# A change to a kernel

A Trainium2 kernel in raw Bass. Each change is traced through the code before it is run; then its result is given, and at the end why.

## The inputs

The reference program's inputs, by name, type and shape:

~~~text
L0_attn_x: float32 [4, 2048, 256]
L0_attn_qkv_w: float32 [768, 256]
L0_attn_qkv_b: float32 [768]
L0_attn_proj_w: float32 [256, 256]
L0_attn_proj_b: float32 [256]
L0_attn_projection_matrix: float32 [64, 16]
L0_ffn_ln_gamma: float32 [256]
L0_ffn_ln_beta: float32 [256]
L0_ffn_mu: float32 [256, 16, 16]
L0_ffn_scale: float32 [1]
L0_ffn_w1: float32 [16, 256, 64]
L0_ffn_b1: float32 [16, 64]
L0_ffn_w2: float32 [16, 64, 256]
L0_ffn_b2: float32 [16, 256]
L1_attn_Wq: float32 [256, 256]
L1_attn_Wk: float32 [256, 256]
L1_attn_Wv: float32 [256, 256]
L1_attn_Wo: float32 [256, 256]
L1_ffn_router_w: float32 [32, 256]
L1_ffn_expert_weights: float32 [32, 256, 256]
~~~

## The kernel

This version passes the check below. Parts that the changes do not touch are left out, as marked.

~~~python
import concourse.bass as bass
from concourse import mybir
from contextlib import ExitStack
import numpy as np
fp32 = mybir.dt.float32
bf16 = mybir.dt.bfloat16
ALU = mybir.AluOpType
ACT = mybir.ActivationFunctionType
AX = mybir.AxisListType.X
ds = bass.ds
B, N, D = 4, 2048, 256
P = 128
TPB = N // P
NT = B * TPB
H, HD = 16, 16
M = 64
DC = D // P
VW = 32
G = H // 4
E0, S0, HID = 16, 16, 64
NS = E0 * S0
# ... lines 22 to 25 left out
class Memory:
    def __init__(self, nc, ctx, stage):
        self.nc, self.ctx, self.stage, self.sems = nc, ctx, stage, []
    def sb(self, name, shape, dt=fp32):
        return self.ctx.enter_context(self.nc.sbuf_tensor(f"{self.stage}_{name}", shape, dt))
    def ps(self, name, shape, dt=fp32):
        return self.ctx.enter_context(self.nc.psum_tensor(f"{self.stage}_{name}", shape, dt))
    def sem(self, name):
        self.sems.append(self.ctx.enter_context(self.nc.semaphore(f"{self.stage}_{name}")))
        return self.sems[-1]
    def clear(self):
        with self.nc.Block() as block:
            @block.gpsimd
            def _(pool):
                for s in self.sems:
                    pool.sem_clear(s)
def in_pairs(eng, front, back):
    front(0, 0)
    front(1, 1)
    back(0, 0)
    with eng.Fori(1, TPB // 4) as q:
        front(q * 2, 0)
        back(q * 2 - 1, 1)
        front(q * 2 + 1, 1)
        back(q * 2, 0)
# ... lines 51 to 57 stand in the diff
    dve.drain()
    v.tensor_scalar(mean, mean, 0.5, None, ALU.mult)
    v.tensor_tensor(t1, t1, t1, ALU.mult)
    v.tensor_scalar(var, var, 1.0 / D, None, ALU.mult)
    dve.drain()
    v.tensor_scalar(t1, t1, 0.25, None, ALU.mult)
    dve.drain()
    v.tensor_tensor(var, var, t1, ALU.add)
    dve.drain()
    for r in range(rounds):
        v.tensor_scalar(ve, var, LN_EPS, None, ALU.add).then_inc(ve_ready, 1)
        dve.wait_ge(root_ready, before + r + 1)
        v.reciprocal(t1, t2)
        dve.drain()
        v.tensor_tensor(t2, t1, t1, ALU.mult)
        dve.drain()
        v.tensor_tensor(t2, t2, ve, ALU.mult)
        dve.drain()
        v.tensor_scalar(t2, t2, -0.5, 1.5, ALU.mult, ALU.add)
        dve.drain()
        if r == 0:
            v.tensor_tensor(rstd, t1, t2, ALU.mult)
            dve.drain()
            if rounds == 2:
                v.tensor_tensor(t1, rstd, rstd, ALU.mult)
                dve.drain()
                v.tensor_tensor(var, var, t1, ALU.mult)
                dve.drain()
        else:
            v.tensor_tensor(t1, t1, t2, ALU.mult)
            dve.drain()
            v.tensor_tensor(rstd, rstd, t1, ALU.mult)
def finish_rstd(nc, mem, keep, st, tiles, rounds):
    scratch = {n: mem.sb(f"ln_{n}", [P, tiles]) for n in ("t1", "t2", "ve", "var")}
    ve_ready, root_ready = mem.sem("ve_ready"), mem.sem("root_ready")
    with nc.Block() as block:
        @block.vector
        def _(dve):
            newton_rstd(nc, dve, keep["mean"][:, 0:tiles], keep["rstd"][:, 0:tiles], st[:, 0:tiles, :], scratch,
                        ve_ready, root_ready, 0, rounds)
        @block.scalar
        def _(act):
            for r in range(rounds):
                act.wait_ge(ve_ready, r + 1)
                nc.scalar.activation(scratch["t2"][:, :], scratch["ve"][:, :], ACT.Sqrt).then_inc(root_ready, 1)
def load_and_constants(nc, mem, io, keep, st):
    X = keep["X"]
# ... lines 105 to 108 left out
    x_loaded = mem.sem("x_loaded")
    made = mem.sem("made")
    mu_loaded, rows_loaded, ss_ready, sumd, root_ready = (mem.sem(n) for n in ("mu_loaded", "rows_loaded", "ss_ready", "sumd", "root_ready"))
    xv = io["x"].rearrange("b (t p) d -> b p t d", p=P)
    with nc.Block() as block:
# ... lines 114 to 117 left out
        def _(act):
# ... lines 119 to 121 left out
            act.dma_start(keep["scol"][:, :], io["scale"].partition_broadcast(P)).then_inc(rows_loaded, 16)
            act.wait_ge(ss_ready, 2)
            nc.scalar.activation(sq[:, 0, :], ty[:, :], ACT.Sqrt).then_inc(root_ready, 1)
# ... lines 125 to 140 left out
        def _(dve):
# ... lines 142 to 147 left out
            dve.wait_ge(root_ready, 1)
# ... lines 149 to 166 left out
def linear_attention(nc, mem, io, keep, st):
    X, mean, rstd, ident = keep["X"], keep["mean"], keep["rstd"], keep["ident"]
    W = mem.sb("qkv_w", [P, DC, 3 * D])
# ... lines 170 to 187 left out
    ln = {n: mem.sb(f"ln_{n}", [P, TPB]) for n in ("t1", "t2", "ve", "var")}
    w_sem = mem.sem("weights")
    fm_sem = mem.sem("fm_loaded")
    fm_zero = mem.sem("fm_zero")
# ... lines 192 to 240 left out
        return by_act, sum((u[0] in BY_ACT) == by_act for u in q_units[:n + 1])
# ... lines 242 to 251 left out
    with ExitStack() as sub:
# ... lines 253 to 257 left out
        x_in, ve_ready, root_ready, zeroed, rc_ready, widened = (m.sem(n) for n in ("x_in", "ve_ready", "root_ready", "zeroed", "rc_ready", "widened"))
# ... lines 259 to 267 left out
        def _(sp):
# ... lines 269 to 272 left out
            for g, blocks in enumerate(BLOCKS):
                rows = keep["xg"][g].rearrange("(q n p) d -> q p n d", n=blocks // 4, p=P)
# ... lines 275 to 278 left out
        def _(dve):
# ... lines 280 to 282 left out
            def functions(b):
# ... lines 284 to 309 left out
                def build_kv():
                    dve.wait_ge(kv_turned, b + 1)
                    for g in range(2):
                        rows = slice(g * M, (g + 1) * M)
# ... lines 314 to 318 left out
                def empty(unit):
                    kind, x, h = unit
# ... lines 321 to 387 left out
        def _(act):
            sc = nc.scalar
            act.sem_inc(q_by_act, 1)
            def functions(b):
                def empty_k(n):
                    qd, kind, c = n // 8, n % 8 // 2, n % 2
# ... lines 394 to 401 left out
                def empty_q(unit):
                    kind, x, h = unit
# ... lines 404 to 456 left out
        def _(pool):
            with pool.Fori(0, B) as b:
                for s in range(TPB):
# ... lines 460 to 464 left out
                    nc.gpsimd.tensor_tensor(X[:, ds(b * TPB + s, 1), :], X[:, ds(b * TPB + s, 1), :], pb[:, :].unsqueeze(1), ALU.add).then_inc(xb_done, 1)
        @block.tensor
        def _(pe):
            mm = nc.tensor.matmul
            def functions(b):
# ... lines 470 to 477 left out
                def make_k(n):
                    qd, kind, c = n // 8, n % 8 // 2, n % 2
# ... lines 480 to 498 left out
                def exponents(s):
# ... lines 500 to 503 left out
                    for c in range(DC):
                        for r in range(2):
                            rows = slice(64 * r, 64 * r + 64)
# ... lines 507 to 520 left out
                def make_q(unit, more):
                    kind, x, h = unit
# ... lines 523 to 545 left out
                    else:
                        pe.wait_ge(q_by_dve, b * QD + q_emptied(("N", x, 1))[1] + 1)
# ... lines 548 to 595 left out
def soft_mixture(nc, mem, io, keep, st):
    X, mean, rstd, ident = keep["X"], keep["mean"], keep["rstd"], keep["ident"]
    mu, ones, gam, bet, scol = keep["mu"], keep["ones"], keep["gam"], keep["bet"], keep["scol"]
    QT, PB = TPB // 4, TPB // 2
    NP = E0 // 2
# ... lines 601 to 607 stand in the diff
    xT = [mem.sb(f"xT{u}", [P, DC, 2 * P]) for u in range(3)]
    cm, mrow, ccol = mem.sb("cm", [P, NS]), mem.sb("mrow", [P, NS]), mem.sb("ccol", [P, 2])
    nrm = [mem.sb(f"nrm{u}", [P, TPB]) for u in range(2)]
    Ed = [mem.sb(f"Ed{u}", [P, 4, NS]) for u in range(2)]
    si, siT, rsi = mem.sb("si", [P, 2, D]), mem.sb("siT", [P, DC, NS]), mem.sb("rsi", [P, 2])
    cmq, dg = Ed[0], siT[:, 0, :].rearrange("p (h q) -> p h q", h=2)
    Hs, Hp = mem.sb("Hs", [P, NP, S0]), mem.sb("Hp", [P, NP, 2 * S0])
    SO = mem.sb("SO", [P, 2, D])
    C = [mem.sb(f"C{u}", [P, 2, NS]) for u in range(3)]
    rs, rr = mem.sb("rs", [P, NT]), mem.sb("rr", [P, NT])
    UNITS = [("A", 0, i) for i in range(PB)]
    AHEAD = 2
    for b in range(B):
        if b + 1 < B:
            UNITS += [("A", b + 1, i) for i in range(AHEAD)]
        for i in range(PB):
            if b + 1 < B and AHEAD + i < PB:
                UNITS.append(("A", b + 1, AHEAD + i))
            UNITS.append(("C", b, i))
    NU, LAST_C = len(UNITS), ("C", B - 1, 0)
# ... lines 628 to 633 stand in the diff
    XN_AT = {}
    for w, (lo, hi) in enumerate(((EARLY, 3 * PB), (3 * PB, 4 * PB))):
# ... lines 636 to 638 left out
    with ExitStack() as sub:
        m = Memory(nc, sub, "sm")
        (loads, ve_ready, root_ready, xn_ready, squared, ss_ready, ss_root, rn_ready, t_done, t_out, p_done, l_out, cm_ready, cm_turned,
         dg_ready, mr_ready, sub_done, ed_ready, ed_used, si_ready, si_turned, siT_ready, h_done, hs_ready, hp_ready, so_done, so_ready,
         c_ready, x_ready) = (m.sem(n) for n in (
             "loads", "ve_ready", "root_ready", "xn_ready", "squared", "ss_ready", "ss_root", "rn_ready", "t_done", "t_out", "p_done",
             "l_out", "cm_ready", "cm_turned", "dg_ready", "mr_ready", "sub_done", "ed_ready", "ed_used", "si_ready", "si_turned",
             "siT_ready", "h_done", "hs_ready", "hp_ready", "so_done", "so_ready", "c_ready", "x_ready"))
        pT = [m.ps(f"pT{u}", [P, DC, 2 * P]) for u in range(2)]
        pL = [m.ps(f"pL{u}", [P, 2, NS]) for u in range(2)]
        pA = [m.ps(f"pA{h}", [P, 512]) for h in range(2)]
# ... lines 650 to 656 stand in the diff
                             (w1[:, 1, :, :], io["w1"][:, P:D, :].rearrange("e p h -> p e h")),
                             (w2[0:HID, :, :], io["w2"].rearrange("(k a) h d -> a h k d", a=2)[0]),
# ... lines 659 to 661 left out
                with nc.allow_non_contiguous_dma(reason="a bias as columns, once"):
                    sp.dma_start(dst, src).then_inc(loads, 16)
# ... lines 664 to 680 stand in the diff
                b, p, n = PARTS[k]
                sl = slice(b * TPB + 2 * n * p, b * TPB + 2 * n * (p + 1))
                dve.wait_ge(squared, b * PB + n * (p + 1))
# ... lines 684 to 696 left out
            def maxima(b, q):
                dve.wait_ge(l_out, b * PB + 2 * q + 2)
# ... lines 699 to 703 left out
            def add(b, i):
                t = b * TPB + 2 * i
                dve.wait_ge(p_done, UNITS.index(("C", b, i)) + 1)
                v.reciprocal(rr[:, t:t + 2], rs[:, t:t + 2])
                dve.drain()
                for u in range(2):
                    last = v.scalar_tensor_tensor(X[:, t + u:t + u + 1, :], pL[UNITS.index(("C", b, i)) % 2][:, u:u + 1, :], rr[:, t + u:t + u + 1],
                                                  X[:, t + u:t + u + 1, :], ALU.mult, ALU.add)
                last.then_inc(x_ready, 1)
                dve.drain()
# ... lines 714 to 721 stand in the diff
                normalise(2 * p)
# ... lines 723 to 725 left out
            normalise(PB)
            norm(PB // 2 - 1)
# ... lines 728 to 734 left out
            for b in range(B):
# ... lines 736 to 740 left out
                def minus_maximum(q):
                    if b or q >= 2:
                        dve.wait_ge(ed_used, b * QT + q - 1)
                    v.tensor_tensor(Ed[q % 2][:, :, :], L[b % 2][:, q * 4:q * 4 + 4, :],
                                    mrow[:, :].unsqueeze(1).broadcast_to([P, 4, NS]), ALU.subtract).then_inc(sub_done, 1)
# ... lines 746 to 762 left out
                dve.wait_ge(ed_used, b * QT + QT)
                for h in range(2):
                    v.reciprocal(rsi[:, h:h + 1], pA[h][:, D:D + 1])
                dve.drain()
                for h in range(2):
# ... lines 768 to 773 stand in the diff
                between(5)
# ... lines 775 to 777 left out
                for h in range(2):
                    last = v.tensor_tensor(SO[:, h, :], pA[h][:, 0:D], b2[:, h, :], ALU.add)
                last.then_inc(so_ready, 1)
                for i in range(PB):
                    add(b, i)
                    for q in range(1, QT):
                        if b + 1 < B and i == max(2 * q + 2 - AHEAD, q - 1):
                            maxima(b + 1, q)
# ... lines 786 to 791 stand in the diff
                    act.drain()
# ... lines 793 to 799 stand in the diff
                b, p, n = PARTS[k]
                sl = slice(b * TPB + 2 * n * p, b * TPB + 2 * n * (p + 1))
                act.wait_ge(ss_ready, k + 1)
                sc.activation(root[:, sl], ss[:, sl], ACT.Sqrt).then_inc(ss_root, 1)
            def turned(n):
# ... lines 805 to 807 left out
                sc.activation(xT[n % 3][:, :, :], pT[n % 2][:, :, :], ACT.Copy).then_inc(t_out, 1)
            def scale_logits(n):
                kind, b, i = UNITS[n]
# ... lines 811 to 822 left out
            def weights(b, i):
                g = b * PB + i
                act.wait_ge(cm_ready, b + 1)
                if g >= 3:
                    act.wait_ge(t_done, UNITS.index(("C", (g - 3) // PB, (g - 3) % PB)) + 1)
                for u in range(2):
                    t = b * TPB + 2 * i + u
                    last = sc.activation(C[g % 3][:, u, :], L[b % 2][:, 2 * i + u, :], ACT.Exp,
                                         bias=nrm[b % 2][:, 2 * i + u:2 * i + u + 1], accum_out=rs[:, t:t + 1])
                last.then_inc(c_ready, 1)
            for r in range(2):
                act.wait_ge(ve_ready, r + 1)
                sc.activation(ln["t2"][:, :], ln["ve"][:, :], ACT.Sqrt).then_inc(root_ready, 1)
# ... lines 836 to 851 left out
            for b in range(B):
# ... lines 853 to 860 left out
                def exponentials(q):
                    act.wait_ge(sub_done, b * QT + q + 1)
                    sc.activation(Ed[q % 2][:, :, :], Ed[q % 2][:, :, :], ACT.Exp).then_inc(ed_ready, 1)
# ... lines 864 to 869 left out
                exponentials(3)
                between(3)
                for i in range(3):
                    weights(b, i)
                act.wait_ge(si_turned, b + 1)
                sc.activation(siT[:, :, :], pM[:, :, :], ACT.Copy).then_inc(siT_ready, 1)
                between(4)
                act.wait_ge(hs_ready, b + 1)
                for a in range(2):
# ... lines 879 to 884 stand in the diff
                if b + 1 == B:
                    turned(UNITS.index(LAST_C))
                for kind, ub, i in rest(b):
                    unit(UNITS.index((kind, ub, i)))
                    if kind == "C" and i + 3 < PB:
                        weights(b, i + 3)
        @block.tensor
        def _(pe):
            mm = nc.tensor.matmul
            def turn(n):
                kind, b, i = UNITS[n]
                if n >= 2:
                    pe.wait_ge(t_out, n - 1)
# ... lines 898 to 904 stand in the diff
                kind, b, i = UNITS[n]
                if n >= 2:
                    before, ob, oi = UNITS[n - 2]
                    pe.wait_ge(l_out if before == "A" else x_ready, ob * PB + oi + 1)
                pe.wait_ge(t_out, n + 1)
                if kind == "C":
# ... lines 911 to 923 left out
            for b in range(B):
# ... lines 925 to 927 left out
                def collect(q):
                    pe.wait_ge(ed_ready, b * QT + q + 1)
# ... lines 930 to 936 stand in the diff
                for h in range(2):
# ... lines 938 to 941 left out
                for h in range(2):
                    last = mm(pM[:, 1, h * P:(h + 1) * P], ones[:, :], dg[:, h, :], start=True, stop=True)
# ... lines 944 to 957 left out
                pe.wait_ge(loads, LOADED)
# ... lines 959 to 967 left out
                for k in range(NP):
                    h, j = k // 4, k % 4
                    last = mm(pA[h][32 * j:32 * j + 32, 0:D], Hp[:, k, :], w2[:, k, :], start=True, stop=True)
                last.then_inc(so_done, 1)
                if b + 1 == B:
                    turn(UNITS.index(LAST_C))
# ... lines 974 to 983 stand in the diff
    xs = [mem.sb(f"xs{u}", [P, 2 * D]) for u in range(2)]
    rqk = [mem.sb(f"rqk{f}", [P, G, 2, 4 * HD]) for f in range(4)]
    rv = [mem.sb(f"rv{f}", [P, H // 2, 3 * HD]) for f in range(4)]
    sq = [mem.sb(f"sq{f}", [P, 3, D]) for f in range(4)]
    qkT = [mem.sb(f"qkT{k}", [P, G, 512]) for k in range(2)]
    z_ready, turned, zT_ready, qk_done, v_done, rot_ready, v_ready, rec_ready, sq_ready, own_ready, summed = (mem.sem(n) for n in (
# ... lines 990 to 996 stand in the diff
    pQK = [mem.ps(f"pQK{u}", [P, 2 * D]) for u in range(2)]
    pV = [mem.ps(f"pV{u}", [P, D]) for u in range(2)]
    pR = [mem.ps(f"pR{u}", [P, G, P]) for u in range(2)]
    NQ = NT // 4
    FIRST = NQ // 2
    first = keep["QT0"][:, 0:2, :].rearrange("p h n -> p (h n)").bitcast(fp32)
    first_parts = keep["KT0"][:, 0:3, :]
    first_in, first_step, first_split, first_out, ones_free = (mem.sem(n) for n in ("first_in", "first_step", "first_split", "first_out", "ones_free"))
    qkT_d = keep["qkT"].rearrange("(b g) r n -> b r g n", g=G)
    v_d = keep["v"].rearrange("(b g) t p e -> b g t p e", g=G)
# ... lines 1007 to 1024 stand in the diff
                        sp.dma_start(v_d[b, :, q * 4 + f, :, :].rearrange("g p e -> p g e"),
                                     rv[f][:, :, :].rearrange("p (g x) e -> p g (x e)", g=G)).then_inc(v_stored[f], 16)
# ... lines 1027 to 1032 stand in the diff
            sp.dma_start(first, keep["qkT"][0]).then_inc(first_in, 16)
            store(1)
            store(2)
            sp.wait_ge(first_split, 4)
            sp.dma_start(keep["terms"][0].rearrange("s r n -> r s n"), first_parts).then_inc(first_out, 16)
            sp.wait_ge(v_stored[0], 16 + 16 * 4)
            sp.wait_ge(v_stored[1], 16 + 16 * 4)
            sp.wait_ge(v_stored[2], 16 + 16 * 4)
            sp.wait_ge(v_stored[3], 16 + 16 * 4)
# ... lines 1042 to 1049 stand in the diff
            for k in range(2):
                sp.wait_ge(qkT_stored[k], 16 + 16 * NQ // 2)
        @block.vector
        def _(dve):
            v = nc.vector
            for f in range(4):
# ... lines 1056 to 1062 stand in the diff
                                ALU.subtract, ALU.mult).then_inc(z_ready, 1)
            def rotate(t, f):
                u = f % 2
# ... lines 1066 to 1072 stand in the diff
            def sums(t, f):
                dve.wait_ge(sq_ready, t + 1)
                dve.wait_ge(own_ready, t + 1)
                v.tensor_reduce(nn[:, ds(t, 1), :], sq[f][:, :, :].rearrange("p a (h e) -> p (a h) e", h=H), AX, ALU.add)\
                 .then_inc(summed, 1)
            def quad(q, *parts):
                for f in range(4):
                    if normalise in parts:
                        normalise(q * 4 + f, f)
                    if sums in parts:
                        sums(q * 4 + f - 8, f)
                    if rotate in parts:
                        dve.wait_ge(rec_ready, q * 4 + f - 3)
# ... lines 1086 to 1092 stand in the diff
        @block.gpsimd
        def _(pool):
            pool.sem_inc(rec_ready, 2)
            def quad(q):
                for f in range(4):
                    u = f % 2
                    pool.wait_ge(rot_ready, q * 4 + f + 3)
                    pool.wait_ge(rqk_turned, q * 4 + f + 1)
                    pool.sem_inc(seen, 1)
                    c4 = xc[u][:, :].rearrange("p (q g r a) -> p q g r a", q=2, g=G, a=2)
                    s4 = xs[u][:, :].rearrange("p (q g r a) -> p q g r a", q=2, g=G, a=2)
                    out = rqk[f][:, :, :, :].rearrange("p g q (r a) -> p q g r a", a=2)
                    nc.gpsimd.tensor_tensor(out[:, :, :, :, 0], c4[:, :, :, :, 0], s4[:, :, :, :, 1], ALU.subtract)
                    nc.gpsimd.tensor_tensor(out[:, :, :, :, 1], s4[:, :, :, :, 0], c4[:, :, :, :, 1], ALU.add).then_inc(rec_ready, 1)
                    pool.wait_ge(summed, q * 4 + f + 1)
                    pool.wait_ge(rec_ready, q * 4 + f + 3)
                    pool.sem_inc(seen, 1)
                    nc.gpsimd.tensor_tensor(sq[f][:, 2, :].rearrange("p (g e) -> p g e", g=G), rqk[f][:, :, 0, :],
                                            rqk[f][:, :, 1, :], ALU.mult).then_inc(own_ready, 1)
            def split(qd):
                g = nc.gpsimd
                cols = slice(qd * 512, qd * 512 + 512)
# ... lines 1115 to 1132 left out
        def _(act):
# ... lines 1134 to 1136 left out
            def turn(q, f):
                act.wait_ge(turned, q * 4 + f + 5)
                nc.scalar.activation(zT[f][:, :, :], pT[f % 2][:, :, :], ACT.Copy).then_inc(zT_ready, 1)
            def value(q, f):
                act.wait_ge(v_done, q * 4 + f + 1)
                act.wait_ge(v_stored[f], q * 16 + 16)
                nc.scalar.activation(rv[f][:, :, :].rearrange("p x (a e) -> p x a e", a=3)[:, :, 0::2, :],
                                     pV[f % 2][:, :].rearrange("p (x a e) -> p x a e", a=2, e=HD), ACT.Copy).then_inc(v_ready, 1)
            def square(q, f):
                act.wait_ge(rec_ready, q * 4 + f + 3)
                act.wait_ge(summed, q * 4 + f + 1)
                nc.scalar.activation(sq[f][:, 0:2, :].rearrange("p q (g e) -> p g q e", g=G), rqk[f][:, :, :, :], ACT.Square).then_inc(sq_ready, 1)
            def empty(q, j, k, f):
# ... lines 1150 to 1152 left out
                nc.scalar.activation(qkT[k][:, :, f * P:(f + 1) * P], pR[f % 2][:, :, :], ACT.Copy).then_inc(qkT_ready, 1)
            def quad(q, before, j, k):
                for f in range(4):
                    turn(q, f)
                    if before is not None:
                        square(before, f)
                    if f:
                        value(q, f - 1)
                    if before is not None:
# ... lines 1162 to 1182 stand in the diff
                for c in range(DC):
# ... lines 1184 to 1201 left out
            def quad(q, before):
                for f in range(4):
                    turn(q, f)
                    if f:
                        project(q, f - 1)
                    if before is not None:
                        turn_qk(before, f)
                project(q, 3)
# ... lines 1210 to 1216 left out
def bound_scores(nc, mem, io, keep, nn):
    ident, nmax, need_max = keep["ident"], keep["nmax"], keep["need_max"]
# ... lines 1219 to 1223 left out
    km_ready, km_turned, dg_ready, spread, squared, rooted, gap_ready, gap_turned = (mem.sem(n) for n in (
# ... lines 1225 to 1227 left out
    with nc.Block() as block:
# ... lines 1229 to 1262 left out
        def _(act):
            act.wait_ge(squared, 1)
            nc.scalar.activation(bd[:, :, :], bd[:, :, :], ACT.Sqrt).then_inc(rooted, 1)
# ... lines 1266 to 1273 left out
TERMS_Q = (0, 0, 0, 1, 1, 2)
TERMS_K = (0, 1, 2, 0, 1, 0)
KR = 6 * HD
KS = KR + 3
VC = 6 * HD
VCOL = (0, HD, 3 * HD, 4 * HD)
def split_terms(v, dve, parts, src):
# ... lines 1281 to 1283 left out
    dve.drain()
# ... lines 1285 to 1296 stand in the diff
    parts = mem.sb("parts", [P, 3, 512], bf16)
    QT, KT = mem.sb("QT", [P, 4, N], bf16), mem.sb("KT", [P, 4, N], bf16)
    mask = mem.sb("mask", [P, P], bf16)
    pm = mem.sb("pm", [P, TPB, 4, 2])
    made, qk_in, split, parts_out, terms_in, scored, reduced, mx_done = (mem.sem(n) for n in (
# ... lines 1302 to 1306 left out
    with nc.Block() as block:
# ... lines 1308 to 1314 left out
        def _(sp):
            need = sp.value_load(need_max[0:1, 0:1], min_val=0, max_val=1)
            with sp.If(need > 0):
                sp.sem_inc(parts_out, 16)
                with sp.Fori(0, B * G) as n:
                    sp.wait_ge(mx_done, n + 1)
                    for qd in range(4):
                        sp.wait_ge(split, n * 4 + qd + 1)
                        sp.dma_start(qk[:, :].unsqueeze(1), keep["qkT"][ds(n, 1), :, qd * 512:(qd + 1) * 512].rearrange("i r n -> r i n")).then_inc(qk_in, 16)
# ... lines 1324 to 1329 left out
        def _(dve):
            need = dve.value_load(need_max[0:1, 0:1], min_val=0, max_val=1)
            with dve.If(need > 0):
# ... lines 1333 to 1336 left out
                with dve.Fori(0, B * G) as n:
                    for qd in range(4):
                        dve.wait_ge(qk_in, (n * 4 + qd) * 16 + 16)
                        dve.wait_ge(parts_out, (n * 4 + qd) * 16 + 16)
                        split_terms(v, dve, parts, qk[:, :]).then_inc(split, 1)
# ... lines 1342 to 1348 left out
                    v.tensor_scalar(nmax[:, ds(n, 1), :, :].rearrange("p i h t -> p i t h"), pm[:, :, :, 0].unsqueeze(1), -1.0, None, ALU.mult).then_inc(mx_done, 1)
# ... lines 1350 to 1368 left out
def attention(nc, mem, io, keep):
# ... lines 1370 to 1372 left out
    HALF = N // 2
# ... lines 1374 to 1377 left out
    UNITS, PLACE = [], {}
# ... lines 1379 to 1396 left out
    qk = [mem.sb(f"qk{k}", [P, 512]) for k in range(2)]
    parts = [mem.sb(f"parts{k}", [P, 3, 512], bf16) for k in range(2)]
    V = [keep["V0"], mem.sb("V1", [P, TPB, VC])]
    QT = [keep["QT0"], mem.sb("QT1", [P, 4, N], bf16)]
    KT = [keep["KT0"], mem.sb("KT1", [P, 4, N], bf16)]
# ... lines 1402 to 1404 left out
    scored, exp_done, masked, pv_done, out_copied, divided, split, sh_turned, sh_split, sh_out, seen = (mem.sem(n) for n in (
        "scored", "exp_done", "masked", "pv_done", "out_copied", "divided", "split", "sh_turned", "sh_split", "sh_out", "seen"))
    ones_made = mem.sem("ones_made")
    qk_in, parts_out, v_loaded, stored = ([mem.sem(f"{x}{k}") for k in range(2)] for x in ("qk_in", "parts_out", "v_loaded", "stored"))
    terms_in = [[mem.sem(f"terms_in{k}{x}") for x in range(2)] for k in range(2)]
# ... lines 1410 to 1419 left out
    with nc.Block() as block:
# ... lines 1421 to 1436 left out
        def _(sp):
# ... lines 1438 to 1448 left out
            def load_half(n, par, half):
                for k in range(2):
                    sp.wait_ge(parts_out[k], n * 32 + half * 16 + 32)
                cols = slice(half * HALF, half * HALF + HALF)
# ... lines 1453 to 1550 left out
        def _(act):
            act.sem_inc(exp_done, 3)
            def body(it, par, j, more):
                for u, (n, heads, banks, width) in enumerate(UNITS):
# ... lines 1555 to 1557 left out
                    nc.scalar.activation(PT[u % 6][:, 0:banks, 0:width], pS[u % 3][:, 0:banks, 0:width], ACT.Exp,
                                         scale=HD ** -0.5).then_inc(exp_done, 1)
            iterations(lambda: None, body)
        @block.tensor
        def _(pe):
            mm = nc.tensor.matmul
# ... lines 1564 to 1623 left out
TAIL = ((0, TPB), (TPB, 2 * TPB), (3 * TPB, TPB))
BLOCKS = [2 * tiles + E1 for _, tiles in TAIL]
def tail(nc, mem, io, keep, st):
    X, mean, rstd, ident = keep["X"], keep["mean"], keep["rstd"], keep["ident"]
    wt, dest, which = keep["wt"], keep["dest"], keep["which"]
    i32 = mybir.dt.int32
    NB, NX, NY, NS_, NO = 4, 4, 2, 4, 8
    ALL = sum(BLOCKS)
# ... lines 1632 to 1635 left out
    NQ = ALL // NB
    NP, AP = NT // 2, ALL // 2
    WIDE = BLOCKS[0] // 2
    W = mem.sb("W", [P, DC, E1, D])
# ... lines 1640 to 1649 left out
    t1, t2 = mem.sb("t1", [P, TPB, E1]), mem.sb("t2", [P, TPB, E1])
    M = [[mem.sb(f"M{k}{u}", [P, TPB, E1], bf16) for u in range(2)] for k in range(2)]
# ... lines 1652 to 1656 left out
    ln = {n: mem.sb(f"ln_{n}", [P, TPB]) for n in ("t1", "t2", "ve", "var")}
# ... lines 1658 to 1664 left out
    small_loaded, w_loaded, projected, x_ready, turned, xT_ready, l_done, l_taken, made, summed, rc_ready = (mem.sem(n) for n in (
        "small_loaded", "w_loaded", "projected", "x_ready", "turned", "xT_ready", "l_done", "l_taken", "made", "summed", "rc_ready"))
    ve_ready, root_ready, mean_ready, masks_ready, less_max, exps = (mem.sem(n) for n in (
        "ve_ready", "root_ready", "mean_ready", "masks_ready", "less_max", "exps"))
# ... lines 1669 to 1693 left out
    with nc.Block() as block:
# ... lines 1695 to 2003 left out
        def _(pe):
            mm = nc.tensor.matmul
# ... lines 2006 to 2032 left out
            def rank(b):
# ... lines 2034 to 2039 left out
                mm(pRk[:, :], onesb[:, :], Inc[b % 2][:, :, :].rearrange("p t e -> p (t e)"), start=False, stop=True).then_inc(ranked, 1)
# ... lines 2041 to 2090 left out
            pe.wait_ge(w_loaded, 2 * DC * 8 * 16)
# ... lines 2092 to 2101 left out
def build(nc, io):
    with ExitStack() as ctx:
        mem = Memory(nc, ctx, "all")
        keep = {"X": mem.sb("X", [P, NT, D]), "ident": mem.sb("ident", [P, P]), "identb": mem.sb("identb", [P, P], bf16),
                "mean": mem.sb("mean", [P, NT]), "rstd": mem.sb("rstd", [P, NT])}
        st = mem.sb("stats", [P, NT, 6])
        def stage(name, f, *args):
            with ExitStack() as sub:
                own = Memory(nc, sub, name)
# ... lines 2111 to 2116 stand in the diff
        keep["gam"], keep["bet"] = ex.sb("gamma", [P, D]), ex.sb("beta", [P, D])
        stage("in", load_and_constants, io, keep, st)
# ... lines 2119 to 2137 stand in the diff
            keep["QT0"], keep["KT0"] = head.sb("QT", [P, 4, N], bf16), head.sb("KT", [P, 4, N], bf16)
# ... lines 2139 to 2149 stand in the diff
    import numpy as _np
    import concourse.bacc as _bacc
# ... lines 2152 to 2169 left out
    io, arrays = {}, {}
    for name, a in laid.items():
        arrays[f"in_{name}"] = a
        io[name] = nc.dram_tensor(f"in_{name}", a.shape, _mybir.dt.from_np(a.dtype), kind="ExternalInput").ap()
    for n, (shape, dtype) in enumerate(_OUTS):
# ... lines 2175 to 2178 left out
~~~

## The check

Each version is built for the chip and then run in the instruction-level simulator with its race detector on. The run must end, and the outputs must be finite and agree with the reference within bounds. A version can fail by a data race, a semaphore race, a deadlock, NaN or inf, wrong values, a read of memory that it has not written, or a refusal by the build. The simulator fills memory that was never written with NaN and refuses most reads of bytes that still belong to an earlier tile. The race detector takes semaphore waits and drains, with what follows from them, as order. Queue order serves between TensorE's matmuls and transposes, except in the row-tile case below; on another engine it does not order a compute instruction's write after an earlier compute instruction's read, whatever the distance. It also counts as data races, when nothing orders them, two engines on one PSUM bank and 32-partition quadrant, reads included; two matmuls from different row tiles of one tiling mode into one bank and quadrant; and two Pool instructions in which different Q7 cores both read or both write the same 16 partitions, the cores being counted from each operand's start partition. A wait on an engine's compute instruction covers its earlier compute instructions. Most reads of SBUF or PSUM bytes last written under another tensor's name are refused, padding included.

## Change 1, to the kernel above

~~~diff
--- before.py
+++ after.py
@@ -51,7 +51,7 @@
     back(TPB // 2 - 1, 1)
 def newton_rstd(nc, dve, mean, rstd, st, scratch, ve_ready, root_ready, before, rounds=1):
     v = nc.vector
-    t1, t2, ve, var = (scratch[n][:, :] for n in ("t1", "t2", "ve", "var"))
+    t1, t2, ve, var = (scratch[n][:, 0:mean.shape[1]] for n in ("t1", "t2", "ve", "var"))
     v.tensor_tensor(mean, st[:, :, 1], st[:, :, 4], ALU.add)
     v.tensor_tensor(t1, st[:, :, 1], st[:, :, 4], ALU.subtract)
     v.tensor_tensor(var, st[:, :, 2], st[:, :, 5], ALU.add)
@@ -601,7 +601,8 @@
     w1, w2 = mem.sb("w1", [P, DC, E0, HID]), mem.sb("w2", [P, NP, D])
     b1, b2 = mem.sb("b1", [P, NP]), mem.sb("b2", [P, 2, D])
     ln = {n: mem.sb(f"ln_{n}", [P, NT]) for n in ("t1", "t2", "ve", "var")}
-    XN = [mem.sb(f"XN{u}", [P, TPB, D + 2]) for u in range(3)]
+    RING = 5 * TPB // 2
+    XN = mem.sb("XN", [P, RING, D + 2])
     L = [mem.sb(f"L{u}", [P, TPB, NS]) for u in range(2)]
     ss, root, rn, tmp = (mem.sb(n, [P, NT]) for n in ("ss", "root", "rn", "tmp"))
     junk = mem.sb("junk", [P, 4, D])
@@ -628,6 +629,8 @@
     def rest(b):
         return UNITS[UNITS.index(("A", b + 1, AHEAD)) if b + 1 < B else UNITS.index(("C", b, 0)):UNITS.index(("C", b, PB - 1)) + 1]
     PARTS = [(b, p, n) for b in range(B) for n in [2 if b == 0 else 4] for p in range(PB // n)]
+    def at(b, t):
+        return (b * TPB + t) % RING
     def part_of(b, i):
         return next(k for k, (pb, p, n) in enumerate(PARTS) if pb == b and i // n == p)
     EARLY = PB + PB // 2
@@ -650,7 +653,7 @@
         pM = m.ps("pM", [P, 2, NS])
         pH = m.ps("pH", [P, NP, S0])
         block = sub.enter_context(nc.Block())
-        LOADED = 16 * (6 + E0)
+        LOADED, LOADS = 16 * (6 + E0), 16 * (6 + E0 + 5)
         @block.sync
         def _(sp):
             for dst, src in ((w1[:, 0, :, :], io["w1"][:, 0:P, :].rearrange("e p h -> p e h")),
@@ -664,17 +667,28 @@
             for e in range(E0):
                 rows = slice(e % 8 * S0, (e % 8 + 1) * S0)
                 sp.dma_start(b2[rows, e // 8, :], io["b2"][e].partition_broadcast(S0)).then_inc(loads, 16)
+            sp.wait_ge(loads, LOADED)
+            for c in range(3):
+                sp.dma_start(keep["W"][:, :, c * D:(c + 1) * D],
+                             io[("WqT", "WkT", "WvT")[c]].rearrange("(c p) n -> p c n", p=P)).then_inc(loads, 16)
+            for dst, src in ((keep["cos"], io["cos"]), (keep["sin"], io["sin"])):
+                sp.dma_start(dst[:, :, :], src.rearrange("(t p) j -> p t j", p=P)).then_inc(loads, 16)
+            sp.wait_ge(loads, LOADS)
         @block.vector
         def _(dve):
             v = nc.vector
+            NEWTONS = 2
             def normalise(g):
                 b, i = g // PB, g % PB
+                if g >= RING // 2:
+                    ob, oi = (g - RING // 2) // PB, (g - RING // 2) % PB
+                    dve.wait_ge(ed_used, ob * QT + oi // 2 + 1)
                 for u in range(2):
-                    t, to = b * TPB + 2 * i + u, XN[b % 3][:, 2 * i + u:2 * i + u + 1, 0:D]
+                    t, to = b * TPB + 2 * i + u, XN[:, at(b, 2 * i + u):at(b, 2 * i + u) + 1, 0:D]
                     v.scalar_tensor_tensor(to, X[:, t:t + 1, :], mean[:, t:t + 1], gam[:, :].unsqueeze(1), ALU.subtract, ALU.mult)
                 dve.drain()
                 for u in range(2):
-                    t, to = b * TPB + 2 * i + u, XN[b % 3][:, 2 * i + u:2 * i + u + 1, 0:D]
+                    t, to = b * TPB + 2 * i + u, XN[:, at(b, 2 * i + u):at(b, 2 * i + u) + 1, 0:D]
                     last = v.scalar_tensor_tensor(to, to, rstd[:, t:t + 1], bet[:, :].unsqueeze(1), ALU.mult, ALU.add)
                 last.then_inc(xn_ready, 1)
             def norm(k):
@@ -714,8 +728,7 @@
                 for u in range(2):
                     v.bn_stats(st[:, t + u:t + u + 1, :], X[:, t + u:t + u + 1, :])
             newton_rstd(nc, dve, mean[:, :], rstd[:, :], st[:, :, :], ln, ve_ready, root_ready, 0, 2)
-            for u in range(3):
-                v.memset(XN[u][:, :, D:D + 2], 1.0)
+            v.memset(XN[:, :, D:D + 2], 1.0)
             v.memset(Hp[:, :, :], 0.0)
             dve.drain()
             for p in range(PB // 2):
@@ -768,6 +781,9 @@
                     last = v.tensor_scalar(si[:, h, :], pA[h][:, 0:D], rsi[:, h:h + 1], None, ALU.mult)
                 last.then_inc(si_ready, 1)
                 between(4)
+                if b + 1 == B:
+                    done = slice(0, (B - 1) * TPB)
+                    newton_rstd(nc, dve, mean[:, done], rstd[:, done], st[:, done, :], {n: ln[n][:, done] for n in ln}, ve_ready, root_ready, NEWTONS, 1)
                 dve.wait_ge(loads, LOADED)
                 dve.wait_ge(h_done, b + 1)
                 v.tensor_tensor(Hs[:, :, :], pH[:, :, :], b1[:, :].unsqueeze(2).broadcast_to([P, NP, S0]), ALU.add).then_inc(hs_ready, 1)
@@ -786,6 +802,7 @@
         @block.scalar
         def _(act):
             sc = nc.scalar
+            NEWTONS = 2
             def square(g):
                 b, i = g // PB, g % PB
                 if g % 2 == 0:
@@ -793,7 +810,7 @@
                 act.wait_ge(xn_ready, g + 1)
                 for u in range(2):
                     t = b * TPB + 2 * i + u
-                    last = sc.activation(junk[:, g % 2 * 2 + u:g % 2 * 2 + u + 1, :], XN[b % 3][:, 2 * i + u:2 * i + u + 1, 0:D], ACT.Square,
+                    last = sc.activation(junk[:, g % 2 * 2 + u:g % 2 * 2 + u + 1, :], XN[:, at(b, 2 * i + u):at(b, 2 * i + u) + 1, 0:D], ACT.Square,
                                          accum_out=ss[:, t:t + 1])
                 last.then_inc(squared, 1)
             def take_root(k):
@@ -879,6 +896,10 @@
                     rows = slice(a * HID, (a + 1) * HID)
                     last = sc.activation(Hp[rows, :, a * S0:(a + 1) * S0], Hs[rows, :, :], ACT.Gelu)
                 last.then_inc(hp_ready, 1)
+                if b + 1 == B:
+                    done = slice(0, (B - 1) * TPB)
+                    act.wait_ge(ve_ready, NEWTONS + 1)
+                    sc.activation(ln["t2"][:, done], ln["ve"][:, done], ACT.Sqrt).then_inc(root_ready, 1)
                 between(5)
                 for part in PARTS_AT.get((b, 5), []):
                     take_root(part)
@@ -898,7 +919,7 @@
                 pe.wait_ge(xn_ready if kind == "A" else c_ready, b * PB + i + 1)
                 for u in range(2):
                     for c in range(DC):
-                        src = XN[b % 3][:, 2 * i + u, c * P:(c + 1) * P] if kind == "A" else C[(b * PB + i) % 3][:, u, c * P:(c + 1) * P]
+                        src = XN[:, at(b, 2 * i + u), c * P:(c + 1) * P] if kind == "A" else C[(b * PB + i) % 3][:, u, c * P:(c + 1) * P]
                         last = nc.tensor.transpose(pT[n % 2][:, c, u * P:(u + 1) * P], src, ident[:, :])
                 last.then_inc(t_done, 1)
             def product(n):
@@ -930,7 +951,7 @@
                     for j in range(4):
                         for h in range(2):
                             t = 4 * q + j
-                            last = mm(pA[h][:, 0:D + 1], Ed[q % 2][:, j, h * P:(h + 1) * P], XN[b % 3][:, t, 0:D + 1],
+                            last = mm(pA[h][:, 0:D + 1], Ed[q % 2][:, j, h * P:(h + 1) * P], XN[:, at(b, t), 0:D + 1],
                                       start=(t == 0), stop=(t == TPB - 1))
                     last.then_inc(ed_used, 1)
                 pe.wait_ge(cm_ready, b + 1)
@@ -974,10 +995,10 @@
                 for u in rest(b):
                     unit(UNITS.index(u))
     m.clear()
-def project_qkv(nc, mem, io, keep, nn):
+def project_qkv(nc, mem, io, keep, nn, st):
     X, mean, rstd, ident = keep["X"], keep["mean"], keep["rstd"], keep["ident"]
-    W = mem.sb("W", [P, DC, 3 * D])
-    cos, sin = mem.sb("cos", [P, NT, HD // 2]), mem.sb("sin", [P, NT, HD // 2])
+    W, cos, sin = keep["W"], keep["cos"], keep["sin"]
+    ln = {n: mem.sb(f"ln_{n}", [P, TPB]) for n in ("t1", "t2", "ve", "var")}
     z = [mem.sb(f"z{f}", [P, D]) for f in range(4)]
     zT = [mem.sb(f"zT{f}", [P, DC, P]) for f in range(4)]
     xc = [mem.sb(f"xc{u}", [P, 2 * D]) for u in range(2)]
@@ -990,7 +1011,7 @@
         "z_ready", "turned", "zT_ready", "qk_done", "v_done", "rot_ready", "v_ready", "rec_ready", "sq_ready", "own_ready", "summed"))
     rqk_turned, qkT_ready = mem.sem("rqk_turned"), mem.sem("qkT_ready")
     seen, ones_made = mem.sem("seen"), mem.sem("ones_made")
-    w_loaded, angles_loaded = mem.sem("w_loaded"), mem.sem("angles_loaded")
+    ve_ready, root_ready = mem.sem("ve_ready"), mem.sem("root_ready")
     qkT_stored = [mem.sem(f"qkT_stored{k}") for k in range(2)]
     v_stored = [mem.sem(f"v_stored{f}") for f in range(4)]
     pT = [mem.ps(f"pT{u}", [P, DC, P]) for u in range(2)]
@@ -1007,18 +1028,12 @@
     with nc.Block() as block:
         @block.sync
         def _(sp):
-            for c in range(3):
-                sp.dma_start(W[:, :, c * D:(c + 1) * D],
-                             io[("WqT", "WkT", "WvT")[c]].rearrange("(c p) n -> p c n", p=P)).then_inc(w_loaded, 16)
-            for b in range(B):
-                for dst, src in ((cos, io["cos"]), (sin, io["sin"])):
-                    sp.dma_start(dst[:, b * TPB:(b + 1) * TPB, :], src.rearrange("(t p) j -> p t j", p=P)).then_inc(angles_loaded, 16)
             for f in range(4):
                 sp.sem_inc(v_stored[f], 16)
             for k in range(2):
                 sp.sem_inc(qkT_stored[k], 16)
             sp.wait_ge(ones_made, 1)
-            def store(b):
+            def store(b, beside=None):
                 for q in range(TPB // 4):
                     for f in range(4):
                         sp.wait_ge(v_ready, b * TPB + q * 4 + f + 3)
@@ -1027,6 +1042,8 @@
                     sp.wait_ge(qkT_ready, b * TPB + q * 4 + 4 + 2)
                     sp.dma_start(qkT_d[b, :, :, q * 512:(q + 1) * 512],
                                  qkT[q % 2][:, :, :]).then_inc(qkT_stored[q % 2], 16)
+                    if beside is not None:
+                        beside(q)
             store(0)
             sp.wait_ge(qkT_stored[0], 48)
             sp.wait_ge(qkT_stored[1], 48)
@@ -1042,8 +1059,7 @@
             sp.dma_start(keep["V0"][:, :, :], keep["v"][0].rearrange("t p e -> p t e")).then_inc(first_out, 16)
             sp.wait_ge(first_out, 32)
             sp.sem_inc(ones_free, 1)
-            load_terms(sp, keep, 0, keep["QT0"], keep["KT0"], slice(0, N), first_out)
-            store(3)
+            store(3, lambda q: load_terms(sp, keep, 0, keep["QT0"], keep["KT0"], slice(0, N), first_out, range(3 * q, 3 * q + 3)))
             sp.wait_ge(first_out, 32 + 192)
             for f in range(4):
                 sp.wait_ge(v_stored[f], 16 + 16 * NQ)
@@ -1056,7 +1072,6 @@
                 last = v.memset(rv[f][:, :, HD:2 * HD], 1.0)
             last.then_inc(ones_made, 1)
             dve.sem_inc(rot_ready, 2)
-            dve.wait_ge(angles_loaded, 16 * 2 * B)
             def normalise(t, f):
                 dve.wait_ge(turned, t + 1)
                 v.tensor_scalar(z[f][:, :].unsqueeze(1), X[:, ds(t, 1), :], mean[:, ds(t, 1)], rstd[:, ds(t, 1)],
@@ -1066,7 +1081,7 @@
                 src = pQK[u][:, :].rearrange("p (h i a) -> p h i a", h=2 * H, a=2)
                 dve.wait_ge(qk_done, t + 1)
                 for table, dst in ((cos, xc), (sin, xs)):
-                    tab = table[:, ds(t, 1), :].unsqueeze(3).broadcast_to([P, 2 * H, HD // 2, 2])
+                    tab = table[:, t % TPB:t % TPB + 1, :].unsqueeze(3).broadcast_to([P, 2 * H, HD // 2, 2])
                     last = v.tensor_tensor(dst[u][:, :].rearrange("p (h i a) -> p h i a", h=2 * H, a=2), src, tab, ALU.mult)
                 last.then_inc(rot_ready, 1)
             dve.sem_inc(summed, 4)
@@ -1086,7 +1101,9 @@
                         rotate(q * 4 + f - 4, f)
             quad(0, normalise)
             quad(1, normalise, rotate)
-            with dve.Fori(2, NQ) as q:
+            late = slice(NT - TPB, NT)
+            newton_rstd(nc, dve, mean[:, late], rstd[:, late], st[:, late, :], ln, ve_ready, root_ready, 0, 1)
+            for q in range(2, NQ):
                 quad(q, normalise, sums, rotate)
             quad(NQ, sums, rotate)
             quad(NQ + 1, sums)
@@ -1162,21 +1179,23 @@
                         empty(before, j, k, f)
                 value(q, 3)
             quad(0, None, 0, 0)
-            with act.Fori(0, NQ // 2 - 1) as j:
-                quad(j * 2 + 1, j * 2, j, 0)
-                quad(j * 2 + 2, j * 2 + 1, j, 1)
-            quad(NQ - 1, NQ - 2, NQ // 2 - 1, 0)
+            act.wait_ge(ve_ready, 1)
+            nc.scalar.activation(ln["t2"][:, :], ln["ve"][:, :], ACT.Sqrt).then_inc(root_ready, 1)
+            for q in range(1, NQ):
+                quad(q, q - 1, (q - 1) // 2, (q - 1) % 2)
+                if q >= NQ - 4:
+                    if q == NQ - 4:
+                        act.wait_ge(ones_free, 1)
+                    h = q - (NQ - 4)
+                    nc.scalar.activation(keep["KT0"][KR:KS, h, :], mean[KR:KS, 0:1].broadcast_to([KS - KR, N]), ACT.Copy, scale=0.0, bias=1.0)
             for f in range(4):
                 square(NQ - 1, f)
                 empty(NQ - 1, NQ // 2 - 1, 1, f)
-            act.wait_ge(ones_free, 1)
-            nc.scalar.activation(keep["KT0"][KR:KS, :, :], mean[KR:KS, 0:1].unsqueeze(2).broadcast_to([KS - KR, 4, N]), ACT.Copy, scale=0.0, bias=1.0)
         @block.tensor
         def _(pe):
             mm = nc.tensor.matmul
             pe.sem_inc(turned, 4)
             pe.sem_inc(rqk_turned, 4)
-            pe.wait_ge(w_loaded, 48)
             def turn(q, f):
                 pe.wait_ge(z_ready, q * 4 + f + 1)
                 pe.wait_ge(zT_ready, q * 4 + f + 1)
@@ -1285,12 +1304,13 @@
     v.tensor_copy(parts[:, 1, :], src)
     dve.drain()
     return v.tensor_tensor(parts[:, 2, :], src, parts[:, 1, :], ALU.subtract)
-def load_terms(sp, keep, n, QT, KT, cols, done):
+def load_terms(sp, keep, n, QT, KT, cols, done, which=range(12)):
     src = keep["terms"]
-    for x, (dst, terms) in enumerate(((QT, TERMS_Q), (KT, TERMS_K))):
-        for slot, part in enumerate(terms):
-            rows = src[ds(n, 1), part, x * 64:(x + 1) * 64, cols].rearrange("i (h e) n -> (i e) h n", h=4)
-            sp.dma_start(dst[slot * HD:(slot + 1) * HD, :, cols], rows).then_inc(done, 16)
+    for k in which:
+        x, slot = k % 2, k // 2
+        dst, terms = ((QT, TERMS_Q), (KT, TERMS_K))[x]
+        rows = src[ds(n, 1), terms[slot], x * 64:(x + 1) * 64, cols].rearrange("i (h e) n -> (i e) h n", h=4)
+        sp.dma_start(dst[slot * HD:(slot + 1) * HD, :, cols], rows).then_inc(done, 16)
 def row_maxima(nc, mem, io, keep):
     nmax, identb, need_max = keep["nmax"], keep["identb"], keep["need_max"]
     qk = mem.sb("qk", [P, 512])
@@ -2111,6 +2131,10 @@
                 f(nc, own, *args)
                 if name in ("in", "n1", "bd"):
                     own.clear()
+        keep["wt"] = mem.sb("wt", [P, 2, NT])
+        keep["dest"] = mem.sb("dest", [P, 2, NT], mybir.dt.int32)
+        keep["which"] = mem.sb("which", [1, sum(BLOCKS)], mybir.dt.int32)
+        keep["need_max"] = mem.sb("need_max", [1, 1], mybir.dt.int32)
         early = ctx.enter_context(ExitStack())
         ex = Memory(nc, early, "ex")
         keep["mu"], keep["ones"], keep["scol"] = ex.sb("mu", [P, DC, NS]), ex.sb("ones", [P, P]), ex.sb("scale", [P, 1])
@@ -2119,19 +2143,17 @@
         keep["xg"] = [nc.dram_tensor(f"rows_in{g}", (blocks * P, D), fp32).ap() for g, blocks in enumerate(BLOCKS)]
         stage("n1", finish_rstd, keep, st, TPB, 1)
         stage("la", linear_attention, io, keep, st)
+        sub3 = ctx.enter_context(ExitStack())
+        front = Memory(nc, sub3, "fr")
+        keep["W"] = front.sb("W", [P, DC, 3 * D])
+        keep["cos"], keep["sin"] = front.sb("cos", [P, TPB, HD // 2]), front.sb("sin", [P, TPB, HD // 2])
         stage("sm", soft_mixture, io, keep, st)
-        early.close()
         keep["qkT"] = nc.dram_tensor("rotated_qk", (B * G, P, N), fp32).ap()
         keep["terms"] = nc.dram_tensor("score_terms", (B * G, 3, P, N), bf16).ap()
         keep["shift"] = nc.dram_tensor("score_shifts", (3, B * G, 4, TPB, P), bf16).ap()
         keep["v"] = nc.dram_tensor("values", (B * G, TPB, P, VC), fp32).ap()
         keep["ao"] = nc.dram_tensor("head_outputs", (B * G, 4, HD, N), fp32).ap()
         keep["yg"] = [nc.dram_tensor(f"rows_out{g}", (blocks * P, D), fp32).ap() for g, blocks in enumerate(BLOCKS)]
-        keep["wt"] = mem.sb("wt", [P, 2, NT])
-        keep["dest"] = mem.sb("dest", [P, 2, NT], mybir.dt.int32)
-        keep["which"] = mem.sb("which", [1, sum(BLOCKS)], mybir.dt.int32)
-        stage("n3", finish_rstd, keep, st, NT, 1)
-        keep["need_max"] = mem.sb("need_max", [1, 1], mybir.dt.int32)
         with ExitStack() as sub:
             head = Memory(nc, sub, "hd")
             keep["nmax"] = head.sb("nmax", [P, B * G, 4, TPB])
@@ -2139,11 +2161,13 @@
             keep["V0"] = head.sb("V", [P, TPB, VC])
             own = sub.enter_context(ExitStack())
             nn = Memory(nc, own, "qk").sb("nn", [P, NT, 3 * H])
-            stage("qk", project_qkv, io, keep, nn)
+            stage("qk", project_qkv, io, keep, nn, st)
             stage("bd", bound_scores, io, keep, nn)
             own.close()
             stage("mx", row_maxima, io, keep)
             stage("at", attention, io, keep)
+        sub3.close()
+        early.close()
         stage("tl", tail, io, keep, st)
 _OUTS = [((4, 2048, 256), 'float32')]
 def kernel(**inputs):
~~~

### Trace

1. Hunks in order.
 - `newton_rstd` slices its scratch to `mean.shape[1]`.
 - `XN` becomes one ring, `RING` = 40 tiles, with `at(b, t)`.
 - SP in `soft_mixture` adds five DMAs into `keep["W"]`, `cos`, `sin` on `loads`.
 - DVE `normalise` waits on `ed_used` for g >= 20. The memset covers the ring.
 - DVE adds a third `newton_rstd` pass for tiles 0..47 when b = 3, after `between(4)`.
 - ACT `square` reads the ring. ACT adds one Sqrt on `ve_ready`/`root_ready` when b = 3, after the `hp_ready` increment.
 - PE transposes and `collect` read the ring.
 - `project_qkv` takes W, cos and sin from `keep`, drops `w_loaded`/`angles_loaded`, and adds a newton pass for tiles 48..63. The DVE and ACT loops are unrolled and `KT0` ones are written one h at a time.
 - `load_terms` takes `which`.
 - `build` moves allocations, drops stage n3 and holds `early` and `sub3` until after attention.

2. Scratch slice. In `finish_rstd` with tiles = 16 the tile is [P, 16] and `mean` is 16 wide, so the slice is whole. In `soft_mixture` the first call has 64 of 64. The new call passes `ln[n][:, 0:48]` and slices 0:48. The shapes agree.

3. Ring arithmetic. Does g overwrite data still needed? g = 20 is b = 2, i = 4: `at` = (32 + 8) % 40 = 0, the slot of g = 0. The wait is `ed_used` >= 0*4 + 0 + 1 = 1, which is `collect(0)` of b = 0, covering tiles 0..3. g = 23 reuses the slots of g = 3 and waits for 2. g = 31 reuses those of g = 11 (b = 1, i = 3) and waits for 4 + 1 + 1 = 6, the collect of tiles 4..7. Each wait names the last PE reader, and earlier transposes of that A unit precede it on PE. No address wraps inside a pair, since 40 is even. Where these calls sit relative to the collects is in `XN_AT` and `between`, left out. The overwrite itself closes.

4. Ones columns. `v.memset(XN[:, :, D:D + 2], 1.0)` covers all 40 slots and `normalise` writes only 0:D, so columns 256 and 257 stay 1.0.

5. New DMAs. The first 22 transfers bring `loads` to 352 = `LOADED`. SP waits for 352 before issuing the other five, so an early completion cannot stand in for a small load at DVE's or PE's `wait_ge(loads, LOADED)`. `sp.wait_ge(loads, LOADS)` for 432 is the block's end on SP. Destinations are allocated before stage sm and read in stage qk. This takes over from `w_loaded` and `angles_loaded`; cos is indexed `t % TPB` with Python t, matching the one 16-tile copy.

6. The third newton pass: its data. `add(b, i)` ends with `bn_stats` on the updated X. At b = 3 all adds of b = 0, 1, 2 were issued earlier on DVE, with drains between (`dve.drain()` before the `si` scaling). `ss`-side normalising of all batches uses the old mean earlier. The inputs are fine.

7. The third newton pass: its semaphores. The first call has `before` = 0 and rounds = 2: `ve_ready` reaches 2, and ACT's `for r in range(2)` brings `root_ready` to 2. The new call has `before` = 2, so `v.tensor_scalar(ve, ...).then_inc(ve_ready, 1)` makes 3 and `dve.wait_ge(root_ready, 3)` follows. ACT has `act.wait_ge(ve_ready, NEWTONS + 1)` = 3, then Sqrt to `root_ready` = 3. The numbers match. `take_root` uses `ss_root`, a different semaphore.

8. The third newton pass: where each side stands. Can ACT reach its Sqrt while DVE waits for it? DVE at b = 3:
 - `si_ready`, then `between(4)`.
 - `newton_rstd(...)`, which stops at `wait_ge(root_ready, 3)`.
 - Only afterwards `wait_ge(loads, LOADED)`, `wait_ge(h_done, 4)`, and `v.tensor_tensor(Hs...).then_inc(hs_ready, 1)`, bringing `hs_ready` from 3 to 4.

 ACT at b = 3:
 - `siT_ready`, then `between(4)`.
 - `act.wait_ge(hs_ready, b + 1)`, that is 4.
 - Two Gelus, then `hp_ready`.
 - Only then `wait_ge(ve_ready, 3)` and the Sqrt that increments `root_ready`.

 DVE holds `hs_ready` at 3 until `root_ready` is 3. ACT holds `root_ready` at 2 until `hs_ready` is 4. `hs_ready` has one increment per b, at that `tensor_tensor`; the printed increments of `root_ready` in this stage are the two initial ones and the new one. Each engine takes its own stream in order, so neither wait can be passed. The cycle is closed on every schedule.

9. Could the printed code break this cycle? For b = 0, 1, 2 the `if b + 1 == B` is false on both sides, so `hs_ready` reaches 3 normally. An extra `root_ready` increment from an omitted line would break the count of step 7 rather than be expected by it. PE stalls too, its second product needing `hp_ready`. Nothing releases the pair.

10. The qk stage, briefly. DVE issues `quad(0)`, `quad(1)`, then newton, waiting for `root_ready` 1. ACT issues `quad(0, None, ...)` and then waits for `ve_ready` 1. ACT's first quad feeds `zT_ready` for tiles 0..3, from which PE gives `qk_done` 1..4 for DVE's rotates in `quad(1)`. Pool needs `rot_ready` 3 onward and `summed` 1..4, preset to 4. No similar cycle appears. Tiles 48..63 get mean and rstd long before `normalise` uses them.

11. `load_terms` beside `store(3)`: `range(3 * q, 3 * q + 3)` over q = 0..3 covers 0..11 once, 12 * 16 = 192, matching `32 + 192`. The ones go to `KT0` partitions 96..98, disjoint from the term rows 0..95. ACT's `ones_free` wait stands after quad 12, which empties the last quad of b = 2 that `store(2)` needs.

12. Allocation. `sub3.close()` precedes `early.close()`, last in first out. About 12 KiB more stays live in the attention stage; its total cannot be formed from the printed lines.

13. Weighing. The certain fault is step 8: at the last batch of the soft mixture, DVE waits for a square root that ACT has placed behind a wait for DVE's later `Hs` write. It depends on no timing. The space total stays a small residual risk. The forecast is a hang in stage sm.

Verdict before the run: it deadlocks (chance of passing: 3 in 100).

### Result

The version deadlocked.

~~~text
DeadlockException: Deadlock detected!
simulate(): machine quiescent with 42 timeline(s) still parked — deadlock:
  core 0 I-7295: parked on SemWait { wait: SyncWait { sync_type: semaphore, id: 137, ant_name: Some("sm_root_ready"), wait_mode: sem_ge_imm, wait_value: Some(3), wait_reg: None }, receive_overhead_ns: 7 }
  core 0 I-7961: parked on SemWait { wait: SyncWait { sync_type: semaphore, id: 158, ant_name: Some("sm_hs_ready"), wait_mode: sem_ge_imm, wait_value: Some(4), wait_reg: None }, receive_overhead_ns: 8 }
  core 0 I-9055: parked on SemWait { wait: SyncWait { sync_type: semaphore, id: 159, ant_name: Some("sm_hp_ready"), wait_mode: sem_ge_imm, wait_value: Some(4), wait_reg: None }, receive_overhead_ns: 29 }
[cut]
~~~

## Trying a fix

Step 8 found this cycle: I-7295 is DVE's wait for `sm_root_ready` 3, I-7961 is ACT's for `sm_hs_ready` 4, and I-9055 (`sm_hp_ready` 4) is PE stalled behind them; the message is cut there. Moving the added DVE pass below the `Hs` write releases ACT.

~~~diff
--- before.py
+++ after.py
@@ -782,10 +782,10 @@
                 last.then_inc(si_ready, 1)
                 between(4)
+                dve.wait_ge(loads, LOADED)
+                dve.wait_ge(h_done, b + 1)
+                v.tensor_tensor(Hs[:, :, :], pH[:, :, :], b1[:, :].unsqueeze(2).broadcast_to([P, NP, S0]), ALU.add).then_inc(hs_ready, 1)
                 if b + 1 == B:
                     done = slice(0, (B - 1) * TPB)
                     newton_rstd(nc, dve, mean[:, done], rstd[:, done], st[:, done, :], {n: ln[n][:, done] for n in ln}, ve_ready, root_ready, NEWTONS, 1)
-                dve.wait_ge(loads, LOADED)
-                dve.wait_ge(h_done, b + 1)
-                v.tensor_tensor(Hs[:, :, :], pH[:, :, :], b1[:, :].unsqueeze(2).broadcast_to([P, NP, S0]), ALU.add).then_inc(hs_ready, 1)
                 between(5)
                 if b + 1 < B:
~~~

DVE now raises `hs_ready` to 4 before it waits for `root_ready` 3, so ACT passes the Gelus, sees `ve_ready` 3 and runs the Sqrt; both sides then go on to `between(5)`. The counts stay as they were, and no memory is added; the build had already accepted the space. The remaining risk is a later fault that the hang hid, such as the reordered `ones_free` wait in stage qk. That weighs less than the repair. Chance of passing: 88 in 100.

The patched version passed the check.

The run confirms that the patch cures the fault: the stage gets past both waits and the outputs agree; it was not run on a chip. No part of the change is lost, but at the last batch the added DVE pass can no longer start before `h_done` arrives. ACT's Sqrt, moved ahead of its `hs_ready` wait, would also open this cycle. The ring and the `ones_free` wait passed only together with the rest.

## Why change 1 failed

The deciding rule comes from the code and the message: an engine's stream cannot pass an unmet wait, so a producer must not stand behind a wait that can be satisfied only after its consumer's own wait for that producer. Before the change these tiles got their `rstd` in stage n3, a block of its own in which neither engine had other work to wait for. A chip would hang too, since the Trainium skill on hangs names unsatisfiable semaphore waits as a cause (chip not run).

The trace in hindsight. The forecast was right, by the real cause. Step 8 decided it by setting both streams side by side; steps 7 and 9 supported it, and the message confirms the waits and the PE stall. Steps 3 and 6 lean on left-out lines for where `normalise` is called. Step 12 left the space total open, and the build reached simulation. The patched version keeps the ring, the loads, the qk stage and the allocations, so its pass answers what steps 3 and 6 left to unprinted lines, as far as the check goes.

To carry over. When a change adds a two-engine exchange to existing streams, check for each side which waits stand before its increment, and whether they can be satisfied only after the other engine's new wait, directly or through a third engine. Matching semaphore counts, as in step 7, do not show this.
